# A change to a kernel

A Trainium2 kernel in raw Bass. Each change is traced through the code before it is run; then its result is given, and at the end why.

## The kernel

This version passes the check below. Parts that the changes do not touch are left out, as marked.

~~~python
import math
import concourse.bass as bass
from concourse import mybir
from contextlib import ExitStack
P = 128
F32 = mybir.dt.float32
BF16 = mybir.dt.bfloat16
I32 = mybir.dt.int32
ALU = mybir.AluOpType
ACT = mybir.ActivationFunctionType
AX = mybir.AxisListType
def gnn_ffn_program(nc, x, src, dst, edge_type, rel_w, h_bias, loop_w, wr, br, w1, b1, w2, b2, out):
    N, D = x.shape
    E = src.shape[0]
    R = rel_w.shape[0]
    H = w1.shape[1]
    KC = D // P
    HC = H // P
    NB = -(-N // P)
    LAST = N - (NB - 1) * P
    CH = 7
    NCH = NB // CH
    J = 3
    EP = 128
    GE = J * EP
    WHOLE_PAIR = J * P
    PAIRS_FULL = E // WHOLE_PAIR
    SLOTS = 8
    RING = 16
    STAGES = 2
    TURNS = (2, 3, 7)
    LAG = 2
    AHEAD = 7
    NG_FULL = E // GE
    NG = -(-E // GE)
    NGT = -(-NG // 8) * 8
    LOAD = 8
    CONSTS = 7
    GT = 5
    ROW = GT * P
    W = P // R
    KR = KC * R
    OPEN = P + W
    WAIT_CLEAR = 3
    LOOP, LOOP_TAKE, CLOSE, CLEAR, RELATION, ENTER, DEVIATE, NORM = -1, 0, 1, 2, 2, 4, 5, 6
    TURN, TURN_TAKE, UP, GELU, DOWN, LEAVE = 7, 8, 9, 10, 12, 13
    TICKS = NG + LAG + LEAVE
    def closing_group(b):
        share = (b + 1) * P / N
        if share >= 1:
            return NG - 1
        spread = 5 * math.sqrt(E * share * (1 - share))
        return min(NG - 1, math.ceil((share * E + spread) / GE) - 1)
    closes = [closing_group(b) for b in range(NB)]
    closed_at = {g: b for b, g in enumerate(closes)}
    closing = {g + LAG: b for b, g in enumerate(closes)}
    assert len(closing) == NB and NG % 2 == 0 and all(closes[b] + LEAVE < closes[b + 2] for b in range(NB - 2))
    SELECTED = max(1, int(0.5 * N)) - 1
    SCALE = 0.7071067811865476
    EPS = 1e-5
    FFN_STEPS = 7
    BANK = 512
    assert NB == NCH * CH and NCH % 2 == 1 and NGT <= GT * P and W * R == P
    ctx = ExitStack()
    with ctx:
        def sb(name, shape, dt=F32):
            return ctx.enter_context(nc.sbuf_tensor(name, shape, dt))
        def sem(name):
            return ctx.enter_context(nc.semaphore(name))
        table = nc.dram_tensor("normed_table", [NB * P, D], F32).ap()
        table_chunks = table.rearrange("(c v p) d -> c p v d", p=P, v=CH)
        residual = nc.dram_tensor("residual", [NB * P, D], F32).ap()
        residual_chunks = residual.rearrange("(c v p) d -> c p v d", p=P, v=CH)
        acc = sb("acc", [P, NB, D])
        messages = sb("messages", [P, RING, J * D])
        rel_sb = sb("rel_sb", [P, KC, R * D])
        w1_sb = sb("w1_sb", [P, KC, H])
        w2_sb = sb("w2_sb", [P, HC, D])
        gather_rows = sb("gather_rows", [P, NGT, J], I32)
        keys = sb("keys", [P, NGT, J], BF16)
        sums = sb("sums", [P, KR, 2 * OPEN])
        closed = sb("closed", [P, KR, P])
        onehot = sb("onehot", [P, SLOTS, J, P])
        hidden = sb("hidden", [P, HC, P])
        flat = acc[:, :, :].rearrange("p b d -> p (b d)")
        def edge_area(k):
            return flat[:, k * GT * GE:(k + 1) * GT * GE]
        src_s, type_s, dst_s = (edge_area(k).bitcast(I32).rearrange("p (t e) -> p t e", t=GT) for k in range(3))
        src_f, key_s = (edge_area(k).rearrange("p (t e) -> p t e", t=GT) for k in (3, 4))
        def row_area(k, dt=F32):
            a = flat[0:1, k * ROW:(k + 1) * ROW]
            return a if dt is F32 else a.bitcast(dt)
        gmin_i, block_i = row_area(0, I32), row_area(1, I32)
        offset_i, parity_i = row_area(2, I32), row_area(3, I32)
        block_f, below, beyond = row_area(4), row_area(5), row_area(6)
        lowest_block, highest_block = (flat[0:1, 5 * GT * GE + k * ROW:5 * GT * GE + k * ROW + NG] for k in range(2))
        ring_rows = messages[:, :, :].rearrange("p s (v d) -> p (s v) d", d=D)
        closed_rows = closed[:, :, :].rearrange("p k n -> p (k n)").rearrange("p (v d) -> p v d", d=D)
        chunk_rows = [ring_rows[:, c * CH:(c + 1) * CH, :] for c in range(NCH - 1)] + [closed_rows[:, 0:CH, :]]
        loop_sb = sb("loop_sb", [P, KC, D])
        normed_x = sb("normed_x", [P, D])
        normed_x_t = sb("normed_x_t", [P, KC, P])
        x_block = sb("x_block", [P, D])
        resid = sb("resid", [P, D])
        position = sb("position", [1, NGT], I32)
        stage = sb("stage", [P, STAGES, D])
        flag_i = sb("flag_i", [1, 1], I32)
# ... lines 108 to 119 left out
        one = sb("one", [P, 1])
# ... lines 121 to 126 left out
        br_b = sb("br_b", [P, 1])
        b1_col = sb("b1_col", [P, HC])
        w_block = sb("w_block", [P, 1])
        w_all = sb("w_all", [P, NB])
        one_rows = one[:, 0:1].broadcast_to([P, P])
        def areas(of):
            at = [0]
            def take(n, dt=F32):
                a = of[:, at[0]:at[0] + n]
                at[0] += n
                return a if dt is F32 else a.bitcast(dt)
            return take
        general_rows_sb, general_messages = (closed[:, h * KR // 2:(h + 1) * KR // 2, :].rearrange("p k n -> p (k n)")
                                             for h in range(2))
        early = areas(hidden[:, :, :].rearrange("p m n -> p (m n)"))
        edge_src, edge_type_i, edge_dst = (early(J, I32) for _ in range(3))
        edge_type_f, edge_dst_f, shifted = (early(J) for _ in range(3))
        of_relation = early(R)
        block_first = early(NB)
        chunk_stats = early(NB * 6).rearrange("p (c v s) -> p c v s", c=NCH, v=CH)
        chunk_moments = early(NB * 2).rearrange("p (c v s) -> p c v s", c=NCH, v=CH)
        chunk_deviation, chunk_rstd, chunk_shift = (early(NB).rearrange("p (c v) -> p c v", c=NCH) for _ in range(3))
        gmin, gspan = (early(GT) for _ in range(2))
        routing = sb("routing", [P, 15 * NB + P + 4 * 15 + 6 + 9 * NB + NB + 1])
        rt = areas(routing)
        compared = rt(15 * NB).rearrange("p (d b) -> p d b", d=15)
        before = rt(P)
        pick_counts, digits, candidates, reached = (rt(15) for _ in range(4))
        above_count, floor_, passed, quota, real, pad_key = (rt(1) for _ in range(6))
        tied, above, key_hi, key_lo, zeros, keep = (rt(NB) for _ in range(6))
        key_i, sign_i, half_i = (rt(NB, I32) for _ in range(3))
        tie_base = rt(NB + 1)
        banks = [ctx.enter_context(nc.psum_tensor(f"bank{i}", [P, BANK], F32)) for i in range(8)]
        pads_set = sem("pads_set")
        node_pad_set = sem("node_pad_set")
        consts = sem("consts")
        edges_in = sem("edges_in")
        x_in = [sem(f"x_in{c}") for c in range(NCH - 1)]
        x_last_in = sem("x_last_in")
        loop_in = sem("loop_in")
        rel_in = sem("rel_in")
        small_in = sem("small_in")
        ffn_w_in = sem("ffn_w_in")
        norm_step = sem("norm_step")
        norm_deviation = sem("norm_deviation")
        norm_scaled = sem("norm_scaled")
        norm_ready = sem("norm_ready")
        stored = sem("stored")
        acc_ready = sem("acc_ready")
        x_block_in = sem("x_block_in")
        resid_ready = sem("resid_ready")
        resid_stored = sem("resid_stored")
        bounds_set = sem("bounds_set")
        resid_in = [sem(f"resid_in{c}") for c in range(NCH)]
        normed_x_in = sem("normed_x_in")
        loop_turned = sem("loop_turned")
        loop_t_ready = sem("loop_t_ready")
        src_f_ready = sem("src_f_ready")
        index_step = sem("index_step")
        keys_flat = sem("keys_flat")
        slab_turned = sem("slab_turned")
        slab_taken = sem("slab_taken")
        spread = sem("spread")
        bad_ready = sem("bad_ready")
        bad_total = sem("bad_total")
        row_step = sem("row_step")
        tables_ready = sem("tables_ready")
        sums_clear = sem("sums_clear")
        gathered = [sem(f"gathered{i}") for i in range(RING)]
        onehot_ready = sem("onehot_ready")
        summed = sem("summed")
        staged = sem("staged")
        turned = sem("turned")
        sum_taken = sem("sum_taken")
        carried = sem("carried")
        closed_ready = sem("closed_ready")
        slot_cleared = sem("slot_cleared")
        agg_ready = sem("agg_ready")
        agg_taken = sem("agg_taken")
        wait_carrier = sem("wait_carrier")
        pool_carrier = sem("pool_carrier")
        ffn_step = sem("ffn_step")
        ffn_deviation = sem("ffn_deviation")
        ffn_norm = sem("ffn_norm")
        ffn_turned = sem("ffn_turned")
        ffn_norm_t = sem("ffn_norm_t")
        ffn_up = sem("ffn_up")
        ffn_gelu = sem("ffn_gelu")
        ffn_down = sem("ffn_down")
        ffn_done = sem("ffn_done")
        general_in = sem("general_in")
        general_pads = sem("general_pads")
        general_rows = sem("general_rows")
        general_cast = sem("general_cast")
        general_turned = sem("general_turned")
        general_t = sem("general_t")
        general_products = sem("general_products")
        general_message = sem("general_message")
        general_shift = sem("general_shift")
        general_onehot = sem("general_onehot")
        general_summed = sem("general_summed")
        general_added = sem("general_added")
        pick_step = sem("pick_step")
        counts_in = sem("counts_in")
        counts_out = sem("counts_out")
        output_ready = sem("output_ready")
        written = sem("written")
        block = ctx.enter_context(nc.Block())
        @block.sync
        def _(sp):
            full_tiles = NG_FULL // P
            rest = NG_FULL - full_tiles * P
            sp.wait_ge(pads_set, 3)
            for a, to in ((dst, dst_s), (src, src_s), (edge_type, type_s)):
                sp.dma_start(to[:, 0:full_tiles, :], a[0:full_tiles * P * GE].rearrange("(t p e) -> p t e", p=P, e=GE)).then_inc(edges_in, 16)
                sp.dma_start(to[0:rest, full_tiles, :], a[full_tiles * P * GE:NG_FULL * GE].rearrange("(p e) -> p e", e=GE)).then_inc(edges_in, 16)
                sp.dma_start(to[rest:rest + 1, full_tiles, 0:E - NG_FULL * GE],
                             a[NG_FULL * GE:E].rearrange("(p e) -> p e", p=1)).then_inc(edges_in, 16)
            sp.dma_start(loop_sb[:, :, :], loop_w.rearrange("(k p) o -> p k o", p=P)).then_inc(loop_in, 16)
            def store(c):
                sp.wait_ge(norm_ready, c + 1)
                sp.dma_start(table_chunks[c], chunk_rows[c]).then_inc(stored, 16)
            for c in range(NCH - 2):
                store(c)
            sp.wait_ge(x_last_in, 32)
            for k in range(KC):
                sp.dma_start(rel_sb[:, k, :].rearrange("p (r o) -> p r o", r=R),
                             rel_w[:, k * P:(k + 1) * P, :].rearrange("r p o -> p r o")).then_inc(rel_in, 16)
            for c in range(NCH - 2, NCH):
                store(c)
            for to, a in ((bias_b, h_bias), (b2_b, b2)):
                sp.dma_start(to[:, :], a.rearrange("(o d) -> o d", o=1).broadcast_to([P, D])).then_inc(small_in, 16)
            sp.dma_start(wr_b[:, :], wr.rearrange("d o -> o d").broadcast_to([P, D])).then_inc(small_in, 16)
            sp.dma_start(br_b[:, :], br.rearrange("(o d) -> o d", o=1).broadcast_to([P, 1])).then_inc(small_in, 16)
            sp.dma_start(b1_col[:, :], b1.rearrange("(m p) -> p m", p=P),
                         allow_slow_non_contiguous=True).then_inc(small_in, 16)
            sp.dma_start(w1_sb[:, :, :], w1.rearrange("(k p) h -> p k h", p=P)).then_inc(ffn_w_in, 16)
            sp.dma_start(w2_sb[:, :, :], w2.rearrange("(m p) d -> p m d", p=P)).then_inc(ffn_w_in, 16)
            table_blocks = table.rearrange("(b p) d -> b p d", p=P)
            residual_blocks = residual.rearrange("(b p) d -> b p d", p=P)
            x_blocks = x[0:(NB - 1) * P, :].rearrange("(b p) d -> b p d", p=P)
            sp.wait_ge(stored, 16 * NCH)
            sp.dma_start(normed_x[:, :], table_blocks[0]).then_inc(normed_x_in, 16)
            sp.dma_start(x_block[:, :], x_blocks[0]).then_inc(x_block_in, 16)
            def keep_residual(b):
                sp.wait_ge(resid_ready, b + 1)
                sp.dma_start(residual_blocks[b], resid[:, :]).then_inc(resid_stored, 16)
            for b in range(1, NB):
                sp.wait_ge(loop_turned, b)
                sp.dma_start(normed_x[:, :], table_blocks[b]).then_inc(normed_x_in, 16)
                sp.wait_ge(agg_taken, b + 1)
                if b < NB - 1:
                    sp.dma_start(x_block[:, :], x_blocks[b]).then_inc(x_block_in, 16)
                else:
                    sp.dma_start(x_block[0:LAST, :], x[(NB - 1) * P:N, :]).then_inc(x_block_in, 16)
                keep_residual(b - 1)
            keep_residual(NB - 1)
            sp.wait_ge(summed, NG)
            sp.wait_ge(agg_ready, NB + 1)
            sp.wait_ge(resid_stored, 16 * NB)
            for c in range(NCH):
                sp.dma_start(chunk_rows[c], residual_chunks[c]).then_inc(resid_in[c], 16)
            for q in range(NB // 4):
                sp.wait_ge(output_ready, 4 * q + 4)
                sp.dma_start(out[4 * q * P:4 * (q + 1) * P, :].rearrange("(b p) d -> p b d", p=P),
                             acc[:, 4 * q:4 * q + 4, :]).then_inc(written, 16)
            sp.wait_ge(output_ready, NB)
            sp.dma_start(out[(NB - 1) * P:N, :], acc[0:LAST, NB - 1, :]).then_inc(written, 16)
            sp.wait_ge(written, 16 * (NB // 4 + 1))
        @block.gpsimd
        def _(pool):
            nc.gpsimd.memset(dst_s[:, GT - 1, :], -1).then_inc(pads_set, 1)
            nc.gpsimd.memset(src_s[:, GT - 1, :], 0).then_inc(pads_set, 1)
            nc.gpsimd.memset(type_s[:, GT - 1, :], 0).then_inc(pads_set, 1)
            nc.gpsimd.memset(closed_rows[:, CH - 1, :], 0.0).then_inc(node_pad_set, 1)
            x_chunks = x[0:(NCH - 1) * CH * P, :].rearrange("(c v p) d -> c p v d", p=P, v=CH)
            last_first = (NCH - 1) * CH
            for c in range(NCH - 1):
                pool.dma_start(chunk_rows[c], x_chunks[c]).then_inc(x_in[c], 16)
            pool.dma_start(closed_rows[:, 0:CH - 1, :],
                           x[last_first * P:(NB - 1) * P, :].rearrange("(v p) d -> p v d", p=P)).then_inc(x_last_in, 16)
            pool.wait_ge(node_pad_set, 1)
            pool.dma_start(closed_rows[0:LAST, CH - 1, :], x[(NB - 1) * P:N, :]).then_inc(x_last_in, 16)
            nc.gpsimd.memset(ident[:, :], 0.0).then_inc(node_pad_set, 1)
            nc.gpsimd.memset(eps[:, :], EPS).then_inc(consts, 1)
            nc.gpsimd.memset(zero[:, :], 0.0).then_inc(consts, 1)
            nc.gpsimd.memset(one[:, :], 1.0).then_inc(consts, 1)
            nc.gpsimd.iota(iota0[:, :], [[1, P]], base=0, channel_multiplier=0,
                           allow_small_or_imprecise_dtypes=True).then_inc(consts, 1)
            nc.gpsimd.iota(part[:, :], [[0, 1]], base=0, channel_multiplier=1,
                           allow_small_or_imprecise_dtypes=True).then_inc(consts, 1)
            nc.gpsimd.iota(block_first[:, :], [[P, NB]], base=0, channel_multiplier=0,
                           allow_small_or_imprecise_dtypes=True).then_inc(consts, 1)
            pool.wait_ge(node_pad_set, 2)
            nc.gpsimd.affine_select(out=ident[:, :], in_=ident[:, :], compare_op=ALU.not_equal, fill=1.0,
                                    base=0, pattern=[[-1, P]], channel_multiplier=1).then_inc(consts, 1)
            nc.gpsimd.memset(sums[:, :, :], 0.0).then_inc(sums_clear, 1)
            pool.wait_ge(src_f_ready, 1)
            for k, of, lag in ((0, lowest_block, 0), (1, highest_block, WAIT_CLEAR)):
                for b in range(NB + 1):
                    first = closes[b - 1] + 1 + lag if b else 0
                    last = min(closes[b] + 1 + lag if b < NB else NG, NG)
                    if first < last:
                        nc.gpsimd.memset(of[:, first:last], float(b + k)).then_inc(bounds_set, 1)
            last_row = pool.to_reg(NB * P - 1)
            def gather(g):
                if g >= RING:
                    pool.wait_ge(summed, g - RING + 1)
                for j in range(J):
                    pool.indirect_dma_start(messages[0:EP, g % RING, j * D:(j + 1) * D], None, table,
                                            bass.IndirectOffsetOnAxis(ap=gather_rows[0:EP, g, j:j + 1], axis=0)).then_inc(gathered[g % RING], 16)
            pool.wait_ge(stored, 16 * NCH)
            pool.wait_ge(slab_taken, GT)
            pool.sem_inc(pool_carrier, 1)
            for g in range(RING):
                gather(g)
            pool.wait_ge(tables_ready, 1)
            flag = pool.value_load(flag_i[0:1, 0:1], min_val=0, max_val=1)
            def general_load(g, whole):
                for to, a in ((edge_src, src), (edge_type_i, edge_type), (edge_dst, dst)):
                    for first, n, parts in (((0, J, P),) if whole else ((0, (E - g * WHOLE_PAIR) // P, P),
                                                                       ((E - g * WHOLE_PAIR) // P, 1, (E - g * WHOLE_PAIR) % P))):
                        if n == 0 or parts == 0:
                            continue
                        piece = a[0:PAIRS_FULL * WHOLE_PAIR].rearrange("(g j p) -> g p j", p=P, j=J)[g] if whole else \
                            a[g * WHOLE_PAIR + first * P:g * WHOLE_PAIR + first * P + n * parts].rearrange("(j p) -> p j", p=parts)
                        pool.dma_start(to[0:parts, first:first + n], piece,
                                       allow_slow_non_contiguous=True).then_inc(general_in, 16)
            def general_gather():
                for j in range(J):
                    pool.indirect_dma_start(general_rows_sb[:, j * D:(j + 1) * D], None, table,
                                            bass.IndirectOffsetOnAxis(ap=edge_src[:, j:j + 1], axis=0),
                                            bounds_check=last_row).then_inc(general_rows, 16)
            with pool.If(flag > 0):
                pool.sem_inc(general_added, 1)
                with pool.Fori(0, PAIRS_FULL) as g:
                    pool.wait_ge(general_added, g * NB + 1)
                    pool.sem_inc(pool_carrier, 1)
                    general_load(g, True)
                    pool.wait_ge(general_in, 48 * (g + 1))
                    pool.sem_inc(pool_carrier, 1)
                    general_gather()
                pool.wait_ge(general_added, PAIRS_FULL * NB + 1)
                nc.gpsimd.memset(edge_src[:, :], 0).then_inc(general_pads, 1)
                nc.gpsimd.memset(edge_type_i[:, :], 0).then_inc(general_pads, 1)
                nc.gpsimd.memset(edge_dst[:, :], -1).then_inc(general_pads, 1)
                pool.wait_ge(general_pads, 3)
                general_load(PAIRS_FULL, False)
                pool.wait_ge(general_in, 48 * (PAIRS_FULL + 1))
                general_gather()
                pool.wait_ge(general_added, (PAIRS_FULL + 1) * NB + 1)
            for g in range(RING, NG):
                gather(g)
        @block.scalar
        def _(act):
            for s in (ffn_norm_t, ffn_gelu, slot_cleared):
                act.sem_inc(s, 1)
            def deviate_chunk(c):
                act.wait_ge(norm_step, 2 * CH * (c + 1))
                nc.scalar.activation(chunk_deviation[:, c, :], chunk_moments[:, c, :, 1], ACT.Sqrt, bias=eps[:, 0:1]).then_inc(norm_deviation, 1)
            def norm_chunk(c):
                act.wait_ge(norm_scaled, 2 * c + 2)
                act.sem_inc(wait_carrier, 1)
                for v in range(CH):
                    last = nc.scalar.activation(chunk_rows[c][:, v, :], chunk_rows[c][:, v, :], ACT.Identity,
                                                bias=chunk_shift[:, c, v:v + 1], scale=chunk_rstd[:, c, v:v + 1])
                last.then_inc(norm_ready, 1)
            def take_tables(kind):
                for n in range(kind * GT, (kind + 1) * GT):
                    k, t = n // GT, n % GT
                    to = (gather_rows, keys)[k]
                    width = min(P, NGT - t * P)
                    act.wait_ge(slab_turned, n + 1)
                    nc.scalar.activation(to[0:EP, t * P:t * P + width, :].rearrange("p g j -> p j g"),
                                         banks[n % 2][0:EP, 0:J * P].rearrange("p (j g) -> p j g", j=J)[:, :, 0:width],
                                         ACT.Copy).then_inc(slab_taken, 1)
            act.wait_ge(consts, CONSTS)
            deviate_chunk(0)
            for c in range(NCH):
                if c + 1 < NCH:
                    deviate_chunk(c + 1)
                norm_chunk(c)
                if c == 1:
                    act.wait_ge(edges_in, 16 * 9)
                    nc.scalar.activation(src_f, src_s, ACT.Copy).then_inc(src_f_ready, 1)
                if c == 3:
                    take_tables(0)
            take_tables(1)
            def stage_group(g):
                act.wait_ge(summed, g + 1)
                nc.scalar.activation(stage[:, g % STAGES, :], banks[g % STAGES][:, 0:D], ACT.Copy).then_inc(staged, 1)
            def close(b):
                act.wait_ge(carried, b + 1)
                act.wait_ge(agg_ready, b + 1)
                nc.scalar.activation(closed[:, :, :], sums[:, :, (b & 1) * OPEN:(b & 1) * OPEN + P], ACT.Copy).then_inc(closed_ready, 1)
            def clear(b):
                act.wait_ge(closed_ready, b + 1)
                nc.scalar.activation(sums[:, :, (b & 1) * OPEN:(b & 1) * OPEN + OPEN],
                                     zero[:, 0:1].unsqueeze(1).broadcast_to([P, KR, OPEN]), ACT.Copy).then_inc(slot_cleared, 1)
            def loop_take(b):
                act.wait_ge(loop_turned, b + 1)
                act.wait_ge(agg_ready, b + 1)
                nc.scalar.activation(normed_x_t[:, :, :].rearrange("p k n -> p (k n)"), banks[4][:, 0:D],
                                     ACT.Copy).then_inc(loop_t_ready, 1)
            def ffn_deviate(b):
                act.wait_ge(ffn_step, FFN_STEPS * b + 3)
                nc.scalar.activation(deviation[:, :], moments[:, 1:2], ACT.Sqrt, bias=eps[:, 0:1]).then_inc(ffn_deviation, 1)
            def ffn_turn_take(b):
                act.wait_ge(ffn_turned, b + 2)
                act.wait_ge(ffn_up, b + 1)
                nc.scalar.activation(normed_t[:, :, :].rearrange("p k n -> p (k n)"), banks[4][:, 0:D],
                                     ACT.Copy).then_inc(ffn_norm_t, 1)
            def ffn_activate(b, half):
                if half == 0:
                    act.wait_ge(ffn_up, b + 2)
                    act.wait_ge(ffn_down, b + 1)
                for m in range(half * HC // 2, (half + 1) * HC // 2):
                    last = nc.scalar.activation(hidden[:, m, :], banks[5 + m // 4][:, m % 4 * P:(m % 4 + 1) * P],
                                                ACT.Gelu_apprx_tanh, bias=b1_col[:, m:m + 1])
                if half == 1:
                    last.then_inc(ffn_gelu, 1)
            act.wait_ge(small_in, 16 * 5)
            act.wait_ge(tables_ready, 1)
            nc.scalar.activation(acc[:, :, :], bias_b[:, :].unsqueeze(1).broadcast_to([P, NB, D]), ACT.Copy).then_inc(acc_ready, 1)
            for g in range(TICKS):
# ... lines 452 to 467 left out
        def _(pe):
# ... lines 469 to 471 left out
            def turn_tables(k):
                slab = (src_f, key_s)[k]
                pe.wait_ge((src_f_ready, keys_flat)[k], 1)
                for t in range(GT):
                    n = k * GT + t
                    if n > 1:
                        pe.wait_ge(slab_taken, n - 1)
                    for j in range(J):
                        last = nc.tensor.transpose(banks[n % 2][0:EP, j * P:(j + 1) * P], slab[:, t, j * EP:(j + 1) * EP], ident[:, :])
                    last.then_inc(slab_turned, 1)
            turn_tables(0)
            pe.wait_ge(keys_flat, 1)
            for t in range(GT):
                last = nc.tensor.matmul(banks[(4, 7)[t // 4]][0:1, t % 4 * P:(t % 4 + 1) * P], gmin[:, t:t + 1],
                                        ident[:, :], start=True, stop=True)
            last.then_inc(spread, 1)
            turn_tables(1)
            pe.wait_ge(bad_ready, 1)
            pe.wait_ge(slab_taken, 2 * GT)
            nc.tensor.matmul(banks[0][:, 0:1], one_rows, bad[:, :], start=True, stop=True).then_inc(bad_total, 1)
            pe.wait_ge(tables_ready, 1)
# ... lines 493 to 521 left out
            def sum_group(g):
                slot = g % RING
                if g % 2 == 0:
                    pe.wait_ge(onehot_ready, g // 2 + 1)
                pe.wait_ge(gathered[slot], 16 * J * (g // RING + 1))
                for j in range(J):
                    last = nc.tensor.matmul(banks[g % STAGES][:, 0:D], onehot[0:EP, g % SLOTS, j, :],
                                            messages[0:EP, slot, j * D:(j + 1) * D], start=(j == 0), stop=(j == J - 1))
                last.then_inc(summed, 1)
            def turn_group(g):
                if g % 2 == 0 and g:
                    pe.wait_ge(sum_taken, g - 1)
                pe.wait_ge(staged, g + 1)
                for k in range(KC):
                    last = nc.tensor.transpose(banks[TURNS[g % 3]][:, k * P:(k + 1) * P],
                                               stage[:, g % STAGES, k * P:(k + 1) * P], ident[:, :])
                last.then_inc(turned, 1)
            def loop_turn(b):
                pe.wait_ge(normed_x_in, 16 * b + 16)
                pe.wait_ge(ffn_norm_t, b + 1)
                for k in range(KC):
                    last = nc.tensor.transpose(banks[4][:, k * P:(k + 1) * P], normed_x[:, k * P:(k + 1) * P], ident[:, :])
                last.then_inc(loop_turned, 1)
            def relation_products(b, k):
                if k == 0:
                    pe.wait_ge(closed_ready, b + 1)
                    pe.wait_ge(loop_t_ready, b + 1)
                for r in range(R):
                    nc.tensor.matmul(banks[4][:, 0:D], closed[:, k * R + r, :], rel_sb[:, k, r * D:(r + 1) * D],
                                     start=(k == 0 and r == 0), stop=False)
                last = nc.tensor.matmul(banks[4][:, 0:D], normed_x_t[:, k, :], loop_sb[:, k, :],
                                        start=False, stop=(k == KC - 1))
                if k == KC - 1:
                    last.then_inc(agg_ready, 1)
            def ffn_turn(b):
                pe.wait_ge(ffn_norm, b + 1)
                for k in range(KC):
                    last = nc.tensor.transpose(banks[4][:, k * P:(k + 1) * P], normed[:, k * P:(k + 1) * P], ident[:, :])
                last.then_inc(ffn_turned, 1)
            def ffn_first(b):
                pe.wait_ge(ffn_norm_t, b + 2)
                pe.wait_ge(ffn_done, 2 * b + 1)
                for m in range(HC):
                    for k in range(KC):
                        last = nc.tensor.matmul(banks[5 + m // 4][:, m % 4 * P:(m % 4 + 1) * P],
                                                w1_sb[:, k, m * P:(m + 1) * P], normed_t[:, k, :],
                                                start=(k == 0), stop=(k == KC - 1))
                last.then_inc(ffn_up, 1)
            def ffn_second(b):
                pe.wait_ge(ffn_gelu, b + 2)
                for m in range(HC):
                    last = nc.tensor.matmul(banks[5][:, 0:D], hidden[:, m, :], w2_sb[:, m, :],
                                            start=(m == 0), stop=(m == HC - 1))
                last.then_inc(ffn_down, 1)
# ... lines 576 to 592 left out
                if g - DOWN in closing:
                    ffn_second(closing[g - DOWN])
            for r in range(8):
                pe.wait_ge(counts_in, r + 1)
                nc.tensor.matmul(banks[0][:, 0:15], one_rows, pick_counts[:, :], start=True, stop=True).then_inc(counts_out, 1)
            pe.wait_ge(counts_in, 9)
            nc.tensor.matmul(banks[0][:, 0:1], one_rows, above_count[:, :], start=True, stop=True)
            nc.tensor.matmul(banks[1][:, 0:NB], one_rows, tied[:, :], start=True, stop=True)
            nc.tensor.matmul(banks[2][:, 0:NB], before[:, :], tied[:, :], start=True, stop=True).then_inc(counts_out, 1)
        @block.vector
        def _(dve):
            V = nc.vector
            count = {}
            for s in (agg_taken, ffn_done):
                dve.sem_inc(s, 1)
            def link(s, ins):
                count[s.name] = count.get(s.name, 0) + 1
                ins.then_inc(s, 1)
                dve.wait_ge(s, count[s.name])
            def moments_of(c):
                for v in range(CH):
                    V.bn_stats(chunk_stats[:, c, v, :], chunk_rows[c][:, v, :]).then_inc(norm_step, 1)
                dve.wait_ge(norm_step, 2 * CH * c + CH)
                dve.sem_inc(wait_carrier, 1)
                for v in range(CH):
                    V.bn_aggr(chunk_moments[:, c, v, :], chunk_stats[:, c, v, :]).then_inc(norm_step, 1)
            def factors_of(c):
                dve.wait_ge(norm_deviation, c + 1)
                V.reciprocal(chunk_rstd[:, c, :], chunk_deviation[:, c, :]).then_inc(norm_scaled, 1)
                dve.wait_ge(norm_scaled, 2 * c + 1)
                V.scalar_tensor_tensor(chunk_shift[:, c, :], chunk_moments[:, c, :, 0], -1.0, chunk_rstd[:, c, :], ALU.mult, ALU.mult).then_inc(norm_scaled, 1)
            def index(ins):
                link(index_step, ins)
            def row(ins):
                link(row_step, ins)
            def index_stage():
                dve.wait_ge(edges_in, 16 * 9)
                last_tile = key_s[:, GT - 1, :]
                index(V.tensor_scalar(last_tile, dst_s[:, GT - 1, :], 0.0, 16384.0, ALU.is_lt, ALU.mult))
                index(V.tensor_tensor(last_tile, last_tile, dst_s[:, GT - 1, :], ALU.add))
                whole = GT - 1
                index(V.tensor_reduce(gmin[:, 0:whole], dst_s[:, 0:whole, :], AX.X, ALU.min))
                index(V.tensor_reduce(gmin[:, whole:], key_s[:, whole:, :], AX.X, ALU.min))
                index(V.tensor_reduce(gspan, dst_s, AX.X, ALU.max))
                index(V.tensor_scalar_min(gmin, gmin, float(N - 1)))
                index(V.tensor_tensor(gspan, gspan, gmin, ALU.subtract))
                index(V.tensor_tensor(key_s, dst_s, gmin.unsqueeze(2).broadcast_to([P, GT, GE]), ALU.subtract))
                V.scalar_tensor_tensor(key_s, type_s, float(W), key_s, ALU.mult, ALU.add).then_inc(keys_flat, 1)
                index(V.tensor_scalar(gspan, gspan, float(W), None, ALU.is_ge))
                index(V.tensor_reduce(bad[:, :], gspan, AX.X, ALU.add))
            def window_stage():
                dve.wait_ge(src_f_ready, 1)
                dve.wait_ge(spread, 1)
                V.tensor_copy(gmin_i[:, 0:BANK], banks[4][0:1, :]).then_inc(row_step, 1)
                V.tensor_copy(gmin_i[:, BANK:ROW], banks[7][0:1, 0:ROW - BANK]).then_inc(row_step, 1)
                count[row_step.name] = 2
                dve.wait_ge(row_step, 2)
                row(V.tensor_scalar(offset_i, gmin_i, P - 1, None, ALU.bitwise_and))
                row(V.tensor_scalar(block_i, gmin_i, P.bit_length() - 1, None, ALU.logical_shift_right))
                row(V.tensor_copy(block_f, block_i))
            def order_stage():
                dve.wait_ge(bounds_set, 2 * NB + 1 - (closes[NB - 1] + 1 + WAIT_CLEAR >= NG))
                row(V.tensor_tensor(below[:, 0:NG], lowest_block, block_f[:, 0:NG], ALU.is_gt))
                row(V.tensor_tensor(beyond[:, 0:NG], block_f[:, 0:NG], highest_block, ALU.is_gt))
                row(V.tensor_tensor(below[:, 0:NG], below[:, 0:NG], beyond[:, 0:NG], ALU.add))
                row(V.tensor_reduce(violations[:, :], below[:, 0:NG], AX.X, ALU.add))
                row(V.tensor_tensor(bad[0:1, :], bad[0:1, :], violations[:, :], ALU.add))
                dve.sem_inc(bad_ready, 1)
                row(V.tensor_tensor(block_f[:, 0:NG], block_f[:, 0:NG], lowest_block, ALU.max))
                row(V.tensor_tensor(block_f[:, 0:NG], block_f[:, 0:NG], highest_block, ALU.min))
                row(V.tensor_copy(block_i, block_f))
                row(V.tensor_scalar(parity_i, block_i, 1, None, ALU.bitwise_and))
                row(V.scalar_tensor_tensor(offset_i, parity_i, float(OPEN), offset_i, ALU.mult, ALU.add))
                row(V.tensor_copy(position[:, :], offset_i[:, 0:NGT]))
            def load_moments(c):
                if c < NCH - 1:
                    dve.wait_ge(x_in[c], 16)
                else:
                    dve.wait_ge(x_last_in, 32)
                moments_of(c)
            load_moments(0)
            for c in range(NCH):
                if c + 1 < NCH:
                    load_moments(c + 1)
                factors_of(c)
                if c == 2:
                    index_stage()
            window_stage()
            order_stage()
            dve.wait_ge(bad_total, 1)
            row(V.tensor_scalar(regular[:, :], banks[0][:, 0:1], 0.0, None, ALU.is_equal))
            row(V.tensor_scalar(flag_i[:, :], regular[0:1, :], -1.0, 1.0, ALU.mult, ALU.add))
            dve.sem_inc(tables_ready, 1)
            def build(q):
                u = 2 * q % SLOTS
                V.tensor_tensor(onehot[0:EP, u:u + 2, :, :].rearrange("p u j c -> p (u j) c"),
                                iota0[0:EP, :].unsqueeze(1).broadcast_to([EP, 2 * J, P]),
                                keys[0:EP, 2 * q:2 * q + 2, :].rearrange("p g j -> p (g j)").unsqueeze(2).broadcast_to([EP, 2 * J, P]),
                                ALU.is_equal).then_inc(onehot_ready, 1)
            dve.wait_ge(slab_taken, 2 * GT)
            build(0)
            dve.wait_ge(sums_clear, 1)
            flag = dve.value_load(flag_i[0:1, 0:1], min_val=0, max_val=1)
            with dve.If(flag > 0):
                dve.wait_ge(acc_ready, 1)
                for s in (general_message, general_cast):
                    dve.sem_inc(s, 1)
                def general_pair(g):
                    dve.wait_ge(general_rows, 16 * J * (g + 1))
                    V.tensor_copy(edge_type_f[:, :], edge_type_i[:, :]).then_inc(general_cast, 1)
                    V.tensor_copy(edge_dst_f[:, :], edge_dst[:, :]).then_inc(general_cast, 1)
                    dve.wait_ge(general_cast, (2 + J * R) * g + 3)
                    for j in range(J):
                        n = J * g + j
                        V.tensor_scalar(of_relation[:, :], iota0[:, 0:R], edge_type_f[:, j:j + 1], None, ALU.is_equal).then_inc(general_cast, 1)
                        dve.wait_ge(general_turned, n + 1)
                        V.tensor_copy(normed_t[:, :, :].rearrange("p k n -> p (k n)"), banks[5][:, 0:D]).then_inc(general_t, 1)
                        dve.wait_ge(general_products, n + 1)
                        for r in range(R):
                            done = (2 + J * R) * g + 3 + j * R + r + 1
                            dve.wait_ge(general_cast, done)
                            to = general_messages[:, j * D:(j + 1) * D]
                            product = banks[r // 2][:, r % 2 * D:(r % 2 + 1) * D]
                            if r == 0:
                                ins = V.tensor_scalar(to, product, of_relation[:, 0:1], None, ALU.mult)
                            else:
                                ins = V.scalar_tensor_tensor(to, product, of_relation[:, r:r + 1], to, ALU.mult, ALU.add)
                            ins.then_inc(general_message if r == R - 1 else general_cast, 1)
                        dve.wait_ge(general_message, n + 2)
# ... lines 722 to 737 left out
            def load_places(g):
                registers = [dve.alloc_register(f"place{g + n}") for n in range(LOAD)]
                dve.load(registers, position[0:1, g:g + LOAD])
                return [dve.snap(register, donate=True, min_val=0, max_val=OPEN + P - 1) for register in registers]
            def add_group(g, places):
                dve.wait_ge(turned, g + 1)
                to = bass.ds(places[g % LOAD], W)
                if g:
                    dve.wait_ge(sum_taken, g)
                if g - 1 in closed_at:
                    dve.wait_ge(carried, closed_at[g - 1] + 1)
                if g - 1 - WAIT_CLEAR in closed_at:
                    dve.wait_ge(slot_cleared, closed_at[g - 1 - WAIT_CLEAR] + 2)
                V.scalar_tensor_tensor(sums[:, :, to], banks[TURNS[g % 3]][:, 0:D].rearrange("p (n m) -> p n m", m=W),
                                       regular[:, 0:1], sums[:, :, to], ALU.mult, ALU.add).then_inc(sum_taken, 1)
            def carry(b):
                slot = (b & 1) * OPEN
                dve.wait_ge(sum_taken, closes[b] + 1)
                dve.wait_ge(slot_cleared, b + 1)
                V.tensor_tensor(sums[:, :, OPEN - slot:OPEN - slot + W], sums[:, :, slot + P:slot + P + W],
                                sums[:, :, OPEN - slot:OPEN - slot + W], ALU.add).then_inc(carried, 1)
            def step(b, n, ins):
                ins.then_inc(ffn_step, 1)
                dve.wait_ge(ffn_step, FFN_STEPS * b + n)
            def ffn_enter(b):
                dve.wait_ge(agg_ready, b + 2)
                dve.wait_ge(x_block_in, 16 * b + 16)
                V.scalar_tensor_tensor(x1[:, :], banks[4][:, 0:D], SCALE, x_block[:, :], ALU.mult, ALU.add).then_inc(agg_taken, 1)
                dve.wait_ge(agg_taken, b + 2)
                step(b, 1, V.tensor_tensor(x1[:, :], x1[:, :], acc[:, b, :], ALU.add))
                step(b, 2, V.bn_stats(stats[:, :], x1[:, :]))
                V.bn_aggr(moments[:, :], stats[:, :]).then_inc(ffn_step, 1)
# ... lines 770 to 786 left out
            def ffn_leave(b):
                dve.wait_ge(ffn_step, FFN_STEPS * b + 7)
                dve.wait_ge(ffn_down, b + 2)
                V.tensor_tensor(acc[:, b, :], banks[5][:, 0:D], b2_b[:, :], ALU.add).then_inc(ffn_done, 1)
                dve.wait_ge(ffn_done, 2 * b + 2)
                V.tensor_scalar(acc[:, b, :], acc[:, b, :], w_all[:, b:b + 1],
                                None, ALU.mult).then_inc(ffn_done, 1)
            def routing_constants():
                link(pick_step, V.tensor_scalar(before[:, :], iota0[:, :], part[:, 0:1], None, ALU.is_gt))
                link(pick_step, V.memset(zeros[:, :], 0.0))
                link(pick_step, V.tensor_scalar(real[:, :], part[:, :], float(LAST), None, ALU.is_lt))
                link(pick_step, V.tensor_scalar(pad_key[:, :], real[:, :], 40000.0, -40000.0, ALU.mult, ALU.add))
                link(pick_step, V.tensor_scalar(digits[:, :], iota0[:, 0:15], 1.0, None, ALU.add))
                link(pick_step, V.memset(tie_base[:, 0:1], 0.0))
                link(pick_step, V.memset(floor_[:, :], -32768.0))
# ... lines 802 to 831 left out
            def radix_round(r, keys, shift):
                link(pick_step, V.tensor_scalar(candidates[:, :], digits[:, :], float(1 << shift), floor_[:, 0:1], ALU.mult, ALU.add))
                link(pick_step, V.tensor_tensor(compared[:, :, :], keys.unsqueeze(1).broadcast_to([P, 15, NB]),
                                                candidates[:, :].unsqueeze(2).broadcast_to([P, 15, NB]), ALU.is_ge))
                V.tensor_reduce(pick_counts[:, :], compared[:, :, :], AX.X, ALU.add).then_inc(counts_in, 1)
                dve.wait_ge(counts_out, r + 1)
                link(pick_step, V.tensor_scalar(reached[:, :], banks[0][:, 0:15], float(SELECTED), None, ALU.is_ge))
                link(pick_step, V.tensor_reduce(passed[:, :], reached[:, :], AX.X, ALU.add))
                link(pick_step, V.scalar_tensor_tensor(floor_[:, :], passed[:, :], float(1 << shift), floor_[:, :], ALU.mult, ALU.add))
# ... lines 841 to 862 left out
            for b in range(NB):
                c, v = b // CH, b % CH
                if v == 0:
                    dve.wait_ge(resid_in[c], 16)
                V.scalar_tensor_tensor(acc[:, b, :], acc[:, b, :], keep[:, b:b + 1], chunk_rows[c][:, v, :],
                                       ALU.mult, ALU.add).then_inc(output_ready, 1)
_NAMES = ["x", "src", "dst", "edge_type_8", "L0_gnn_weight", "L0_gnn_h_bias", "L0_gnn_loop_weight",
          "L0_ffn_wr", "L0_ffn_br", "L0_ffn_w1", "L0_ffn_b1", "L0_ffn_w2", "L0_ffn_b2"]
def kernel(**inputs):
# ... lines 872 to 877 left out
    for name in _NAMES:
        a = _np.ascontiguousarray(inputs[name])
        arrays[f"in_{name}"] = a
        args.append(nc.dram_tensor(f"in_{name}", a.shape, _mybir.dt.from_np(a.dtype), kind="ExternalInput").ap())
    shape = _np.shape(inputs["x"])
    args.append(nc.dram_tensor("node_out", shape, _mybir.dt.float32, kind="ExternalOutput").ap())
# ... lines 884 to 887 left out
~~~

## The check

Each version is built for the chip and then run in the instruction-level simulator with its race detector on. The run must end, and the outputs must be finite and agree with the reference within bounds. A version can fail by a data race, a semaphore race, a deadlock, NaN or inf, wrong values, a read of memory that it has not written, or a refusal by the build. The simulator fills memory that was never written with NaN and refuses most reads of bytes that still belong to an earlier tile.

## Change 1, to the kernel above

~~~diff
--- before.py
+++ after.py
@@ -68,7 +68,7 @@
         def sem(name):
             return ctx.enter_context(nc.semaphore(name))
         table = nc.dram_tensor("normed_table", [NB * P, D], F32).ap()
-        table_chunks = table.rearrange("(c v p) d -> c p v d", p=P, v=CH)
+        table_chunks = table.rearrange("(c p v) d -> c p v d", p=P, v=CH)
         residual = nc.dram_tensor("residual", [NB * P, D], F32).ap()
         residual_chunks = residual.rearrange("(c v p) d -> c p v d", p=P, v=CH)
         acc = sb("acc", [P, NB, D])
@@ -160,6 +160,7 @@
         pads_set = sem("pads_set")
         node_pad_set = sem("node_pad_set")
         consts = sem("consts")
+        src_in = sem("src_in")
         edges_in = sem("edges_in")
         x_in = [sem(f"x_in{c}") for c in range(NCH - 1)]
         x_last_in = sem("x_last_in")
@@ -231,17 +232,19 @@
         counts_out = sem("counts_out")
         output_ready = sem("output_ready")
         written = sem("written")
+        full_tiles = NG_FULL // P
+        rest = NG_FULL - full_tiles * P
+        last_first = (NCH - 1) * CH
+        last_whole = (N - last_first * P) // CH
+        last_rest = N - last_first * P - last_whole * CH
         block = ctx.enter_context(nc.Block())
         @block.sync
         def _(sp):
-            full_tiles = NG_FULL // P
-            rest = NG_FULL - full_tiles * P
-            sp.wait_ge(pads_set, 3)
-            for a, to in ((dst, dst_s), (src, src_s), (edge_type, type_s)):
-                sp.dma_start(to[:, 0:full_tiles, :], a[0:full_tiles * P * GE].rearrange("(t p e) -> p t e", p=P, e=GE)).then_inc(edges_in, 16)
-                sp.dma_start(to[0:rest, full_tiles, :], a[full_tiles * P * GE:NG_FULL * GE].rearrange("(p e) -> p e", e=GE)).then_inc(edges_in, 16)
-                sp.dma_start(to[rest:rest + 1, full_tiles, 0:E - NG_FULL * GE],
-                             a[NG_FULL * GE:E].rearrange("(p e) -> p e", p=1)).then_inc(edges_in, 16)
+            sp.wait_ge(pads_set, 1)
+            sp.dma_start(src_s[:, 0:full_tiles, :], src[0:full_tiles * P * GE].rearrange("(t p e) -> p t e", p=P, e=GE)).then_inc(src_in, 16)
+            sp.dma_start(src_s[0:rest, full_tiles, :], src[full_tiles * P * GE:NG_FULL * GE].rearrange("(p e) -> p e", e=GE)).then_inc(src_in, 16)
+            sp.dma_start(src_s[rest:rest + 1, full_tiles, 0:E - NG_FULL * GE],
+                         src[NG_FULL * GE:E].rearrange("(p e) -> p e", p=1)).then_inc(src_in, 16)
             sp.dma_start(loop_sb[:, :, :], loop_w.rearrange("(k p) o -> p k o", p=P)).then_inc(loop_in, 16)
             def store(c):
                 sp.wait_ge(norm_ready, c + 1)
@@ -295,18 +298,25 @@
             sp.wait_ge(written, 16 * (NB // 4 + 1))
         @block.gpsimd
         def _(pool):
-            nc.gpsimd.memset(dst_s[:, GT - 1, :], -1).then_inc(pads_set, 1)
             nc.gpsimd.memset(src_s[:, GT - 1, :], 0).then_inc(pads_set, 1)
-            nc.gpsimd.memset(type_s[:, GT - 1, :], 0).then_inc(pads_set, 1)
-            nc.gpsimd.memset(closed_rows[:, CH - 1, :], 0.0).then_inc(node_pad_set, 1)
-            x_chunks = x[0:(NCH - 1) * CH * P, :].rearrange("(c v p) d -> c p v d", p=P, v=CH)
-            last_first = (NCH - 1) * CH
+            pool.wait_ge(pads_set, 1)
+            nc.gpsimd.memset(closed_rows[P - 32:P, 0:CH, :], 0.0).then_inc(node_pad_set, 1)
+            x_chunks = x[0:last_first * P, :].rearrange("(c p v) d -> c p v d", p=P, v=CH)
             for c in range(NCH - 1):
                 pool.dma_start(chunk_rows[c], x_chunks[c]).then_inc(x_in[c], 16)
-            pool.dma_start(closed_rows[:, 0:CH - 1, :],
-                           x[last_first * P:(NB - 1) * P, :].rearrange("(v p) d -> p v d", p=P)).then_inc(x_last_in, 16)
             pool.wait_ge(node_pad_set, 1)
-            pool.dma_start(closed_rows[0:LAST, CH - 1, :], x[(NB - 1) * P:N, :]).then_inc(x_last_in, 16)
+            pool.dma_start(closed_rows[0:last_whole, 0:CH, :],
+                           x[last_first * P:last_first * P + last_whole * CH, :].rearrange("(p v) d -> p v d", v=CH)).then_inc(x_last_in, 16)
+            pool.dma_start(closed_rows[last_whole:last_whole + 1, 0:last_rest, :],
+                           x[N - last_rest:N, :].rearrange("(p v) d -> p v d", p=1)).then_inc(x_last_in, 16)
+            nc.gpsimd.memset(dst_s[:, GT - 1, :], -1).then_inc(pads_set, 1)
+            nc.gpsimd.memset(type_s[:, GT - 1, :], 0).then_inc(pads_set, 1)
+            pool.wait_ge(pads_set, 3)
+            for a, to in ((dst, dst_s), (edge_type, type_s)):
+                pool.dma_start(to[:, 0:full_tiles, :], a[0:full_tiles * P * GE].rearrange("(t p e) -> p t e", p=P, e=GE)).then_inc(edges_in, 16)
+                pool.dma_start(to[0:rest, full_tiles, :], a[full_tiles * P * GE:NG_FULL * GE].rearrange("(p e) -> p e", e=GE)).then_inc(edges_in, 16)
+                pool.dma_start(to[rest:rest + 1, full_tiles, 0:E - NG_FULL * GE],
+                               a[NG_FULL * GE:E].rearrange("(p e) -> p e", p=1)).then_inc(edges_in, 16)
             nc.gpsimd.memset(ident[:, :], 0.0).then_inc(node_pad_set, 1)
             nc.gpsimd.memset(eps[:, :], EPS).then_inc(consts, 1)
             nc.gpsimd.memset(zero[:, :], 0.0).then_inc(consts, 1)
@@ -407,7 +417,7 @@
                     deviate_chunk(c + 1)
                 norm_chunk(c)
                 if c == 1:
-                    act.wait_ge(edges_in, 16 * 9)
+                    act.wait_ge(src_in, 16 * 3)
                     nc.scalar.activation(src_f, src_s, ACT.Copy).then_inc(src_f_ready, 1)
                 if c == 3:
                     take_tables(0)
@@ -626,7 +636,7 @@
             def row(ins):
                 link(row_step, ins)
             def index_stage():
-                dve.wait_ge(edges_in, 16 * 9)
+                dve.wait_ge(edges_in, 16 * 6)
                 last_tile = key_s[:, GT - 1, :]
                 index(V.tensor_scalar(last_tile, dst_s[:, GT - 1, :], 0.0, 16384.0, ALU.is_lt, ALU.mult))
                 index(V.tensor_tensor(last_tile, last_tile, dst_s[:, GT - 1, :], ALU.add))
@@ -675,8 +685,7 @@
                 if c + 1 < NCH:
                     load_moments(c + 1)
                 factors_of(c)
-                if c == 2:
-                    index_stage()
+            index_stage()
             window_stage()
             order_stage()
             dve.wait_ge(bad_total, 1)
~~~

### Trace

1. The diff in order.
- `table_chunks` becomes `(c p v)`.
- Semaphore `src_in` is added.
- `full_tiles`, `rest`, `last_first`, `last_whole` and `last_rest` are now defined outside the engine bodies.
- Sync waits `pads_set` 1 and loads only `src_s`, incrementing `src_in` three times by 16.
- Pool clears the `src_s` tail, waits, clears `closed_rows[96:128, 0:7]`, loads x as `(c p v)`, and loads the last chunk in two pieces. It then clears the `dst_s` and `type_s` tails, waits `pads_set` 3 and issues six edge loads on `edges_in`.
- ACT waits `src_in` 48. DVE waits `edges_in` 96.
- `index_stage()` moves from c == 2 to after the norm loop.

2. Sizes. Printed constraints: the ring has 16*3 = 48 rows of D, and chunks 0..NCH-2 take 7 each, so NCH-1 <= 6. NB = 7*NCH with NCH odd. `lowest_block` starts at element 5*1920 = 9600 of `flat`, and `product` puts two relations in a bank, so D = 256 fits. A count of NB = 21 gives only 5376 elements, and NB = 35 gives 8960, both too small. So NB = 49, NCH = 7, `last_first` = 42, and N lies in 6145..6272.

3. Does each table row still hold its own node? The load puts node c*896 + 7p + v at partition p, slot v. The store `table_chunks[c]` sends partition p, slot v to row c*896 + 7p + v. For c = 0, p = 0, v = 1 that is node 1 to row 1; for c = 3, p = 10, v = 2 it is 2760 both ways; the final row is 6271. `bn_stats`, the scale and the shift are all per (p, v), so no code between depends on the node number. Both sides agree.

4. Other readers of those buffers: `table_blocks` views the DRAM by `(b p)` and reads block b's nodes in order, which is right with rows in natural order. The gathers index by row. `residual_chunks` keeps `(c v p)`, and the final loop reads `chunk_rows[c][:, v, :]` for block b = 7c + v, which needs exactly that old layout. The residual is written by `residual_blocks[b]`. Left alone correctly.

5. Last chunk. N - 5376 lies in 769..896, so `last_whole` lies in 109..128. The first piece covers partitions 0..`last_whole`-1, all seven slots. The second puts `last_rest` rows in partition `last_whole`, from x row N - `last_rest` = 5376 + 7*`last_whole`. Is anything unwritten? The clear covers partitions 96..127, and `last_whole` is at least 109, so no gap exists. Pad rows are zero; their variance is 0, `eps` keeps the root positive, and the result is finite. The clear starts at partition 96 with 32 partitions. If N - 5376 were a multiple of 7, `last_rest` would be 0 and the second load would be empty or out of bounds. N is not printed, so this stays a small uncertainty.

6. Order of clear and load: `pool.wait_ge(node_pad_set, 1)` stands before both last-chunk loads. The chunks 0..5 loads write `messages`, untouched by the clear. `x_last_in` gets 32 from two loads, which both `load_moments(6)` and sync await. `ident` brings `node_pad_set` to 2, as before.

7. `pads_set`: could the wait for 1 on sync be met by a different clear? Three clears raise `pads_set`, and `pool.wait_ge(pads_set, 1)` stands after the `src_s` clear and before the other two are issued. Value 1 can only be the `src_s` clear. The other two reach 3, and Pool waits 3 before its edge loads. These waits also respect the skill's warning that Pool program order does not order its cores.

8. Edge completion. `src_in`: 3*16 = 48, matching ACT's wait. `edges_in`: 2 arrays * 3 loads = 96, matching DVE's wait. Each wait asks for the full total, so the Trainium skill's warning on DMA semaphores, that partial counts say nothing about which bytes landed, is met. The tail clears of `dst_s` and `type_s` reach DVE through Pool's wait and the loads' completion.

9. ACT used to know that all nine loads were complete. Does it or a successor rely on that? The copy reads only `src_s` and writes area 3. The later write over all of `acc` waits `tables_ready`, which DVE raises after its `edges_in` wait and all row operations. Pool's bound memsets after `src_f_ready` write `flat` from 9600 up, outside the areas 0..9599 being loaded. No overlap.

10. `window_stage` writes `row_area` 0..4479 in partition 0, over `src_s`, `type_s` and part of `dst_s`. It waits `src_f_ready` (ACT's read of `src_s` finished) and `spread`, which PE issues after `keys_flat`, the final DVE read of type. Reads of `dst_s` were waited by `index` links. Ordered.

11. Deadlock with the moved stage? ACT at c == 3 calls `take_tables(0)` and waits `slab_turned` 1..5. PE's `turn_tables(0)` needs only `src_f_ready` and `slab_taken` up to 3, before it waits `keys_flat`. So ACT returns to chunk 4 without DVE's index work. DVE's factors for 4, 5 and 6 wait `norm_deviation` 5..7, which ACT supplies in its loop (deviate c+1 comes before norm c). `take_tables(1)` comes after ACT's loop and needs `keys_flat`; DVE reaches it after factors 6, with no wait on `take_tables(1)`. No cycle. PE's opening lines are left out; they cannot be judged.

12. Pool startup: ACT's first wait is `consts` 7, raised after the edge loads are issued. Pool's waits there are only on its own memsets. `src_f_ready` needs ACT through chunk 1, whose x loads were issued earlier. `stored` 112 needs all norms, which need neither the gathers nor the index stage. All advance.

13. Index scratch: `gmin` and `gspan` are taken after `chunk_shift` in `early`, so they never share bytes with norm scratch that ACT may still be reading for chunk 6. `key_s` in area 4 is apart from `chunk_rows`. PE's bank 4 and 7 writes precede DVE's reads by `spread`. The DMA operands are int32 to int32 and fp32 to fp32, so issue from Pool or SP is legal either way. One more semaphore stays below the 256 on the core, of which some are reserved.

14. Weighing: the riskiest new access is the split load of the last chunk over a clear of 32 partitions, closed by `last_whole` >= 109 and `pool.wait_ge(node_pad_set, 1)`. The next is the shared `pads_set`, whose value 1 is the `src_s` clear. Only an unlucky N remains open. The forecast is a pass.

Verdict before the run: it passes the check (chance of passing: 91 in 100).

### Result

The version passed the check. It also gave the right result on a Trainium2 chip.

## Why change 1 passed

A near version failed with a data race:

~~~text
RaceCondition: Serialization hazard (Pool instruction with Q7 core 6 writing SBUF partitions 96-111 then Pool instruction with Q7 core 0 writing SBUF partitions 96-111): the earlier instruction is Pool instruction #5 and engine Pool is only synchronized with Pool instructions through #4 when the current instruction issues; two Q7 cores both reading, or both writing, the same 16 SBUF partitions at the same time can corrupt data and hang the Pool engine (seen on trn2 hardware). Make the Pool engine wait for the earlier instruction's completion before it issues the current one.
Earlier instruction:
[cut]
~~~

From that version to this one:

~~~diff
--- before.py
+++ after.py
@@ -300,4 +300,5 @@
         def _(pool):
             nc.gpsimd.memset(src_s[:, GT - 1, :], 0).then_inc(pads_set, 1)
+            pool.wait_ge(pads_set, 1)
             nc.gpsimd.memset(closed_rows[P - 32:P, 0:CH, :], 0.0).then_inc(node_pad_set, 1)
             x_chunks = x[0:last_first * P, :].rearrange("(c p v) d -> c p v d", p=P, v=CH)
~~~

The easiest place to break was the pair of Pool clears at the top of the Pool body. `nc.gpsimd.memset(src_s[:, GT - 1, :], 0)` starts at partition 0, so Q7 core 6 writes partitions 96-111. The new `nc.gpsimd.memset(closed_rows[P - 32:P, 0:CH, :], 0.0)` starts at partition 96; the cores are counted from there, so core 0 writes 96-111. The bytes differ, yet two cores write the same 16 partitions.

The near version differs only by lacking `pool.wait_ge(pads_set, 1)` between them. Its message names core 6, then core 0, both writing 96-111, and asks for a wait on the earlier instruction's completion. The part shown does not print the operands, but the one differing line waits for the `src_s` clear alone, and the version with it passed, so these two clears are the pair. The deciding rule comes from the message. The Trainium skill adds that consecutive Pool instructions are no barrier between cores.

The opposite change of start is closed too: `pool.wait_ge(node_pad_set, 1)` stands before the `dst_s` clear, which starts at partition 0 again. In the version before, the first four clears all start at partition 0, so each core kept its own partitions.

The new x layout holds because load and store both use `(c p v)`. The last chunk's two loads wait for the clear.

The trace in hindsight. The forecast was right, but the decisive hazard was only half seen. Step 7 found the line that matters, `pool.wait_ge(pads_set, 1)`, and credited it mainly with making value 1 unambiguous; it mentioned the Pool cores only in general. Step 5 noted that the clear "starts at partition 96 with 32 partitions" without asking which cores serve it. Neither compared core 6 of one clear with core 0 of the next.

Two steps are loose in detail, and neither changes the forecast. Step 10 gives `window_stage` all of elements 0..4479, but it writes only the rows of `gmin_i`, `block_i`, `offset_i` and `block_f`, over `src_s` and `type_s`; `order_stage` later writes `parity_i`, `below` and `beyond`, and only there is part of `dst_s` overwritten. Step 9 calls 0..9599 the areas being loaded, but the edge loads fill only 0..5759; `src_f` and `key_s` take the rest. The other steps hold. Recounted: 5 * 1920 = 9600, 7 * 640 = 4480, 42 * 128 = 5376, 16 * 6 = 96 and 16 * 7 = 112.

Step 5's doubt about an empty last piece is settled for the shape that was run. Step 11 left PE's opening lines open; the pass shows no deadlock there.

To carry over. When a change makes a Pool compute instruction start at another partition than its neighbours, count the Q7 cores from each operand's start and check that a completion wait separates instructions in which different cores touch the same 16 partitions, even if the bytes differ.
